# A change to a kernel

A Trainium2 kernel in raw Bass. Each change is traced through the code before it is run; then its result is given, and at the end why.

## The inputs

The reference program's inputs, by name, type and shape:

~~~text
L0_attn_hidden_states: float32 [2, 2048, 256]
L0_attn_Wq: float32 [256, 256]
L0_attn_bq: float32 [256]
L0_attn_Wqa: float32 [256, 16]
L0_attn_bqa: float32 [16]
L0_attn_Wk: float32 [256, 256]
L0_attn_bk: float32 [256]
L0_attn_Wka: float32 [256, 16]
L0_attn_bka: float32 [16]
L0_attn_Wt: float32 [256, 256]
L0_attn_bt: float32 [256]
L0_ffn_norm_weight: float32 [256]
L0_ffn_router_w: float32 [8, 256]
L0_ffn_sw1: float32 [256, 1024]
L0_ffn_sb1: float32 [1024]
L0_ffn_sw2: float32 [1024, 256]
L0_ffn_sb2: float32 [256]
L0_ffn_ew1: float32 [8, 256, 1024]
L0_ffn_eb1: float32 [8, 1024]
L0_ffn_ew2: float32 [8, 1024, 256]
L0_ffn_eb2: float32 [8, 256]
~~~

## The kernel

This version passes the check below. Parts that the changes do not touch are left out, as marked.

~~~python
from contextlib import ExitStack
import numpy as np
import concourse.bass as bass
from concourse import mybir
ALU = mybir.AluOpType
ACT = mybir.ActivationFunctionType
F32 = mybir.dt.float32
F32R = mybir.dt.float32r
I32 = mybir.dt.int32
U32 = mybir.dt.uint32
X = mybir.AxisListType.X
P = 128
D, KD = 256, 2
H, MH = 1024, 8
E = 8
NH = 16
B, S = 2, 2048
T = B * S
NT = T // P
CH = 4
NC = NT // CH
ROWS = {"S": 4, "A": 4, "B": 2, "C": 1}
PATTERN = "ABACABACABCABACABACABCABABC"
NA, NBT, NCT = (PATTERN.count(k) for k in "ABC")
SLOTS = NA + NBT + NCT
# ... lines 26 to 34 stand in the diff
SCALE = float(D // NH) ** -0.5
C_ID, C_TRI, C_ONE = 0, P, 2 * P
C_EYE = 3 * P
C_HM = C_EYE + KD * D
C_IOTA = C_HM + KD * NH
C_SCAN = C_IOTA + NT * E
# ... lines 41 to 49 stand in the diff
A_WQA = 5 * KD * D
A_WKA = A_WQA + KD * 32
A_BQ = A_WKA + KD * 32
A_BK = A_BQ + KD
# ... lines 54 to 57 left out
def build(nc, x, consts, attn, norm, bt, wpack, b1pack, b2pack, out):
    with ExitStack() as ctx:
        def sb(name, shape, dt=F32):
            return ctx.enter_context(nc.sbuf_tensor(name, shape, dt))
        def ps(name, shape):
# ... lines 63 to 76 stand in the diff
        pq = sb("pq", [P, B, KD])
        pk = sb("pk", [P, B, KD])
        small = sb("small", [P, B, 8])
        mrow = sb("mrow", [1, B, 32])
        top = sb("top", [P, 8, NT])
# ... lines 82 to 87 left out
        offs = sb("offs", [P, 3, E])
        edge = sb("edge", [P, 2, E])
        lift = sb("lift", [P, 2, E])
        half_u, whole_u, over = sb("half_u", [P, E]), sb("whole_u", [P, E]), sb("over", [P, E])
# ... lines 92 to 105 stand in the diff
        prob = flat[:, 0:B * 512].rearrange("p (b n) -> p b n", b=B)
        route = flat.rearrange("p (r n) -> p r n", r=8)
        pr, pr2, ra, oh1, oh2, oh = (route[:, i, :].rearrange("p (t e) -> p t e", e=E) for i in range(6))
# ... lines 109 to 117 stand in the diff
            stats = early.enter_context(nc.sbuf_tensor("stats", [P, NT, 6], F32))
            ssum, sdif, sm2, mean, var, vare, rstd, nmr = (
                early.enter_context(nc.sbuf_tensor(name, [P, NT], F32))
                for name in ("ssum", "sdif", "sm2", "mean", "var", "vare", "rstd", "nmr"))
            gk = early.enter_context(nc.sbuf_tensor("gk", [P, KD, B, 32], F32))
            pool_sb = early.enter_context(nc.sbuf_tensor("pool_sb", [P, B, KD, NH], F32))
            dtmp = early.enter_context(nc.sbuf_tensor("dtmp", [P, B, KD, NH], F32))
        xhl = sb("xhl", [P, KD, 2, 512], F32R)
# ... lines 126 to 133 stand in the diff
        ident = cst[:, C_ID:C_ID + P]
        tri = cst[:, C_TRI:C_TRI + P]
        ones = cst[:, C_ONE:C_ONE + P]
        iota = cst[:, C_IOTA:C_IOTA + NT * E].rearrange("p (t e) -> p t e", e=E)
# ... lines 138 to 152 left out
        aq = spare[:, 1, 832:896].rearrange("p (k h) -> p k h", k=KD)
        bk_ = spare[:, 1, 896:1024].rearrange("p (b k h) -> p b k h", b=B, k=KD)
        crow, chi = xin[0:2, 0, 0, 0:D], xin[0:2, 0, 1, 0:D]
# ... lines 156 to 165 stand in the diff
        x_loaded = [sem(f"x_loaded{c}") for c in range(NC)]
        cst_loaded, att_loaded, bt_loaded = sem("cst_loaded"), sem("att_loaded"), sem("bt_loaded")
        raw_loaded = [sem("raw_loaded0"), sem("raw_loaded1")]
        b_loaded = [sem("b_loaded0"), sem("b_loaded1")]
        w_hi = [sem("w1_hi"), sem("w2_hi")]
        w_lo = [sem("w1_lo"), sem("w2_lo")]
# ... lines 172 to 182 stand in the diff
        xnT_ps, xnT_ready = sem("xnT_ps"), sem("xnT_ready")
        fold_ps, fold_sb = sem("fold_ps"), sem("fold_sb")
        rowmax_ready, rowmaxT_ps, headmax_ready = sem("rowmax_ready"), sem("rowmaxT_ps"), sem("headmax_ready")
        max_ps = sem("max_ps")
        score_ps, bias_ready, prob_ready = sem("score_ps"), sem("bias_ready"), sem("prob_ready")
        pooled_div, pooledT_ps = sem("pooled_div"), sem("pooledT_ps")
        rsum_ready, probT_ps, probT_ready = sem("rsum_ready"), sem("probT_ps"), sem("probT_ready")
        pooled_ps, pooled_sb = sem("pooled_ps"), sem("pooled_sb")
        headed_ps, headed_sb = sem("headed_ps"), sem("headed_sb")
        mix_ready, m_ps, m_ready, crow_ready = sem("mix_ready"), sem("m_ps"), sem("m_ready"), sem("crow_ready")
        proj_ps, x1_ready = sem("proj_ps"), sem("x1_ready")
        var2_ready, zscale_ready = sem("var2_ready"), sem("zscale_ready")
        z_even, z_odd, zT_ps, zT_ready = sem("z_even"), sem("z_odd"), sem("zT_ps"), sem("zT_ready")
        nmr2_ready = sem("nmr2_ready")
        logits_sb, lgT_ps = sem("logits_sb"), sem("lgT_ps")
        logits_ps, el_ready, onehot_ready = sem("logits_ps"), sem("el_ready"), sem("onehot_ready")
        rank_ps, routed = sem("rank_ps"), sem("routed")
        up_ps, hid_ready, down_done, out_done = sem("up_ps"), sem("hid_ready"), sem("down_done"), sem("out_done")
        blkT_ps = sem("blkT_ps")
        combined_half = sem("combined_half")
        token_rows = [sem(f"token_rows{r}") for r in range(RING)]
        combined, out_stored = sem("combined"), sem("out_stored")
        kinds = "S" * SA + PATTERN + "S" * SZ
        NG = len(kinds)
        nrow = [ROWS[k] for k in kinds]
        G0 = [sum(2 * r for r in nrow[:g]) for g in range(NG + 1)]
        Q0 = [sum(nrow[:g]) for g in range(NG + 1)]
        use = [min(max(g - SA + 1, 0), SLOTS + 1) for g in range(NG)]
        nth = [kinds[:g].count(kinds[g]) for g in range(NG)]
        slot_of = [nth[g] + {"A": 0, "B": NA, "C": NA + NBT}[kinds[g]] for g in range(SA, SA + SLOTS)]
        unit_of = [{"A": 4 * nth[g], "B": 4 * NA + 2 * nth[g], "C": 4 * NA + 2 * NBT + nth[g]}[kinds[g]]
# ... lines 214 to 219 stand in the diff
            def load_x(c):
                sp.dma_start(x_sb[:, c * CH:(c + 1) * CH, :],
                             x_rows[:, c * CH:(c + 1) * CH, :]).then_inc(x_loaded[c], 16)
            load_x(0)
            load_x(1)
            sp.dma_start(cst[:, :], consts).then_inc(cst_loaded, 16)
            load_x(2)
            load_x(3)
            sp.dma_start(att[:, :], attn).then_inc(att_loaded, 16)
            sp.dma_start(nw[:, :], norm).then_inc(att_loaded, 16)
            for c in range(4, NC):
                load_x(c)
            sp.dma_start(bt_bc[:, :], bt.to_broadcast([P, D])).then_inc(bt_loaded, 16)
            def matrix(u, h, e):
                if not (isinstance(u, int) and u == 0):
                    sp.wait_ge(w_lo[h], u)
                src = wpack[e] if isinstance(e, int) else wpack[bass.ds(e, 1)].rearrange("a p n -> (a p) n")
                sp.dma_start(raw[:, h, :], src[:, h * W2:(h + 1) * W2]).then_inc(raw_loaded[h], 16)
            def biases(u, e):
                if isinstance(e, int):
                    one, two = b1pack[e], b2pack[e:e + 1, :]
                else:
# ... lines 242 to 257 stand in the diff
                if t >= 4 * SA:
                    sp.wait_ge(out_done, Q0[SA + SLOTS] + t - 4 * SA + 2)
                sp.dma_start(out_rows[:, t:t + 2, :], x_sb[:, t:t + 2, :]).then_inc(out_stored, 16)
            def expert_id(j):
                return sp.value_load(eid[0:1, slot_of[j]:slot_of[j] + 1], min_val=0, max_val=E - 1)
            sp.wait_ge(routed, 1)
            e = expert_id(0)
# ... lines 265 to 295 stand in the diff
                store_rows(n)
# ... lines 297 to 308 stand in the diff
                nc.gpsimd.tensor_tensor(rstd[:, a:z], vare[:, a:z], half[:], ALU.pow).then_inc(rstd_ready, 1)
            for c in range(NC):
# ... lines 311 to 348 stand in the diff
            def turn_rows(q):
                pe.wait_ge(xn_even, q + 1)
                pe.wait_ge(xn_odd, q + 1)
# ... lines 352 to 393 left out
            def turn_max(i):
                pe.wait_ge(rowmax_ready, i + 1)
                nc.tensor.transpose(psD[0:1, i % B, 0:P], small[:, i % B, 1:2], ident).then_inc(rowmaxT_ps, 1)
# ... lines 397 to 442 left out
            def project(q):
# ... lines 444 to 450 left out
                for tt in range(2):
                    t = 2 * q + tt
                    dst = psU[:, proj_bank[q], tt * D:(tt + 1) * D]
# ... lines 454 to 539 left out
            router(1)
            def ranks():
                pe.wait_ge(onehot_ready, 1)
# ... lines 543 to 558 stand in the diff
                for j in range(2 * nrow[g]):
                    n = G0[g] + j
# ... lines 561 to 572 stand in the diff
                for q in range(nrow[g]):
                    n = Q0[g] + q
                    if n >= 2:
# ... lines 576 to 592 stand in the diff
                    last = nc.tensor.transpose(psU[:, r, i * P:(i + 1) * P], lgT[:, r, i * P:(i + 1) * P], ident)
                last.then_inc(lgT_ps, 1)
            pe.wait_ge(el_ready, 2)
            for g in range(NG):
# ... lines 597 to 606 stand in the diff
        def _(act):
            copy = ACT.Copy
            def rows_out(q):
                act.wait_ge(xnT_ps, q + 1)
                nc.scalar.activation(xT[:, :, q * 256:(q + 1) * 256],
                                     psT[:, q % 2, :].rearrange("p (k n) -> p k n", k=KD),
                                     copy).then_inc(xnT_ready, 1)
            for c in range(NC):
                act.wait_ge(nmr_ready, c + 1)
                for t in range(c * CH + 1, (c + 1) * CH, 2):
                    nc.scalar.activation(z_sb[:, t, :], x_sb[:, t, :], ACT.Identity, bias=nmr[:, t:t + 1],
                                         scale=rstd[:, t:t + 1]).then_inc(xn_odd, 1)
# ... lines 619 to 621 left out
            def split_hi(h, u, slot):
                act.wait_ge(raw_loaded[h], 16 * (u + 1))
                for half in (slice(0, W2 // 2), slice(W2 // 2, W2)):
                    nc.scalar.activation(whi[:, slot, half], raw[:, h, half], copy).then_inc(w_hi[h], 1)
# ... lines 626 to 630 left out
            def probs_out(i):
                act.wait_ge(probT_ps, i + 1)
                nc.scalar.activation(eT[:, i % B].rearrange("p i g h -> p (i g h)"), psU[:, 2 + i % B, :],
                                     copy).then_inc(probT_ready, 1)
            def pooled_out(i):
                b = i % B
                act.wait_ge(rsum_ready, i + 1)
                nc.scalar.activation(pooled[:, b, :], psD[:, b, C_POOL:C_POOL + D], copy,
                                     scale=small[:, b, 6:7]).then_inc(pooled_div, 1)
            def mix_out(b):
                act.wait_ge(m_ps, b + 1)
                nc.scalar.activation(mt[:, b].rearrange("p k n -> p (k n)"), psU[:, b, :], copy).then_inc(m_ready, 1)
            def z_out(q):
                act.wait_ge(zT_ps, q + 1)
                for k in range(KD):
                    last = nc.scalar.activation(xT[:, k, q * 256:(q + 1) * 256], psT[:, q % 2, k * 256:(k + 1) * 256],
                                                copy, scale=nw[:, k:k + 1])
                last.then_inc(zT_ready, 1)
            def logits_out(r):
                act.wait_ge(logits_ps, r + 1)
                nc.scalar.activation(lgT[:, r, :], psD[:, r, :], copy).then_inc(logits_sb, 1)
# ... lines 652 to 668 left out
            for c in range(NC):
# ... lines 670 to 672 left out
                for t in range(c * CH + 1, (c + 1) * CH, 2):
                    nc.scalar.activation(z_sb[:, t, :], x_sb[:, t, :], ACT.Identity, bias=nmr[:, t:t + 1],
                                         scale=zscale[:, t:t + 1]).then_inc(z_odd, 1)
                z_out(2 * c)
                z_out(2 * c + 1)
                if c == NC // 2:
# ... lines 679 to 692 stand in the diff
                    if n >= 4:
# ... lines 694 to 704 stand in the diff
            for r in range(2):
                act.wait_ge(lgT_ps, r + 1)
                nc.scalar.activation(
                    pr[:, r * 16:(r + 1) * 16, :].rearrange("p (g i) e -> p i g e", g=4),
                    psU[:, r, :].rearrange("p (i g e) -> p i g e", i=4, g=4)[:, :, :, 0:E],
# ... lines 710 to 717 stand in the diff
                    nc.scalar.activation(tot[:], psD[:, 1, NT * E:2 * NT * E].rearrange("p (t e) -> p e t", e=E),
                                         copy).then_inc(rank_read, 1)
                if g + 1 < NG and use[g + 1] > use[g]:
                    u = use[g + 1]
                    act.wait_ge(down_done, Q0[g])
# ... lines 723 to 725 left out
        def _(dve):
            count = [0]
            def link(ins):
                count[0] += 1
                ins.then_inc(dve_step, 1)
                dve.wait_ge(dve_step, count[0])
            V = nc.vector
            def moments(c, rms, ready):
# ... lines 734 to 746 left out
                V.scalar_tensor_tensor(vare[:, a:z], vare[:, a:z], EPS_RMS, var[:, a:z],
                                       ALU.mult, ALU.add).then_inc(ready, 1)
            def normalise(c):
                dve.wait_ge(rstd_ready, c + 1)
                a, z = c * CH, (c + 1) * CH
                V.scalar_tensor_tensor(nmr[:, a:z], mean[:, a:z], -1.0, rstd[:, a:z],
                                       ALU.mult, ALU.mult).then_inc(nmr_ready, 1)
                for t in range(a, z, 2):
                    V.tensor_scalar(z_sb[:, t, :], x_sb[:, t, :], mean[:, t:t + 1], rstd[:, t:t + 1],
                                    ALU.subtract, ALU.mult).then_inc(xn_even, 1)
            def row_max(i):
                dve.wait_ge(score_ps, i + 1)
                V.tensor_reduce(small[:, i % B, 1:2], psU[:, i % B, :], X, ALU.max).then_inc(rowmax_ready, 1)
# ... lines 760 to 842 left out
            def project_chunk(c):
                for q in (2 * c, 2 * c + 1):
                    dve.wait_ge(proj_ps, q + 1)
                    pair = x_sb[:, 2 * q:2 * q + 2, :]
# ... lines 847 to 853 left out
            def normalise_chunk(c):
                dve.wait_ge(zscale_ready, c + 1)
                a, z = c * CH, (c + 1) * CH
                V.scalar_tensor_tensor(nmr[:, a:z], mean[:, a:z], -1.0, zscale[:, a:z],
                                       ALU.mult, ALU.mult).then_inc(nmr2_ready, 1)
                for t in range(a, z, 2):
                    V.tensor_scalar(z_sb[:, t, :], x_sb[:, t, :], mean[:, t:t + 1], zscale[:, t:t + 1],
                                    ALU.subtract, ALU.mult).then_inc(z_even, 1)
# ... lines 862 to 896 left out
            for c in range(4, NC + 1):
                if c < NC:
                    project_chunk(c)
                normalise_chunk(c - 1)
# ... lines 901 to 909 stand in the diff
                    n = G0[g] + j
                    part = slice(j * 512, (j + 1) * 512)
                    dve.wait_ge(hid_ready, n + 1)
                    if nrow[g] < 4:
                        V.tensor_copy(hhi[:, part], hid[:, n % 4, :]).then_inc(hhi_ready, 1)
                        dve.wait_ge(hhi_ready, casts[g] + j + 1)
                    V.tensor_tensor(hlo[:, part], hid[:, n % 4, :], hhi[:, part].bitcast(F32),
                                    ALU.subtract).then_inc(hlo_ready, 1)
# ... lines 918 to 933 stand in the diff
                    V.tensor_tensor(row, acc[:, 0, :], b2[:, u % 2, :], ALU.add).then_inc(half_added, 1)
                dve.wait_ge(half_added, n + 1)
                V.tensor_tensor(row, acc[:, 1, :], row, ALU.add).then_inc(out_done, 1)
            def half_lo(h, u, n):
                half = slice(n * W2 // 2, (n + 1) * W2 // 2)
                slot = (2 * u + h) % 3
# ... lines 940 to 943 left out
            def finish(g):
                u = use[g] + 1
                fresh = g + 1 < NG and use[g + 1] == u
                if g + 1 < NG:
                    turned_lo(g + 1)
                if nrow[g] == 4:
                    out_rows_of(g, 0)
                    if fresh:
                        half_lo(0, u, 0)
                    out_rows_of(g, 1)
                    if fresh:
                        half_lo(0, u, 1)
                    out_rows_of(g, 2)
                    if fresh:
                        half_lo(1, u, 0)
                        half_lo(1, u, 1)
                    out_rows_of(g, 3)
                else:
                    half_lo(0, u, 0)
                    half_lo(0, u, 1)
                    for q in range(nrow[g]):
                        out_rows_of(g, q)
                    half_lo(1, u, 0)
                    half_lo(1, u, 1)
# ... lines 968 to 1043 left out
            def experts_of_slots():
                rho = cst[:, C_RHO:C_RHO + SLOTS * E].rearrange("p (n e) -> p n e", e=E)
                first = 0
                for row, skip in ((0, 0), (1, NA), (2, NA + NBT)):
                    n = SLOTS - skip
                    last = V.tensor_tensor(bcmp[:, first:first + n, :], rho[:, skip:, :],
                                           ends[:, row:row + 1, :].to_broadcast([P, n, E]), ALU.is_ge)
                    first += n
                link(last)
                nB, nC = NBT + NCT, NCT
                four, two, one = slots[:, 0:SLOTS], slots[:, SLOTS:SLOTS + nB], slots[:, SLOTS + nB:SLOTS + nB + nC]
                more, most = slots[:, SLOTS + nB + nC:SLOTS + 2 * nB + nC], slots[:, SLOTS + 2 * nB + nC:SLOTS + 2 * nB + 2 * nC]
                link(V.tensor_reduce(slots[:, 0:first], bcmp, X, ALU.add))
                V.tensor_scalar(more, two, -float(E), None, ALU.add)
                link(V.tensor_scalar(most, one, -float(E), None, ALU.add))
                V.scalar_tensor_tensor(more, four[:, NA:], float(E), more, ALU.is_ge, ALU.mult)
                link(V.scalar_tensor_tensor(most, two[:, NBT:], float(E), most, ALU.is_ge, ALU.mult))
                link(V.tensor_tensor(four[:, NA:], four[:, NA:], more, ALU.add))
# ... lines 1062 to 1076 stand in the diff
                r = n % RING
                dve.wait_ge(token_rows[r], 32 * (n // RING + 1))
                for k in range(2):
                    for i in range(2):
# ... lines 1081 to 1115 stand in the diff
    c[:, C_ID:C_ID + P] = np.eye(P)
    c[:, C_TRI:C_TRI + P] = p[:, None] < p[None, :]
    c[:, C_ONE:C_ONE + P] = 1
# ... lines 1119 to 1121 left out
    c[:, C_IOTA:C_IOTA + NT * E] = np.tile(np.arange(E), NT)
    c[:, C_SCAN:C_SCAN + E * NT] = np.tile(np.arange(NT) > 0, E)
    c[:, C_THR:C_THR + E * MAXU] = np.tile(np.arange(MAXU) * P, E)
# ... lines 1125 to 1133 stand in the diff
    return np.ascontiguousarray(m.reshape(KD, P, -1).transpose(1, 0, 2).reshape(P, -1))
def kernel(**inputs):
    import concourse.bacc as bacc
    from concourse.bass_utils import run_bass_kernel_spmd
    a = {k: np.asarray(v) for k, v in inputs.items()}
    A, F = "L0_attn_", "L0_ffn_"
# ... lines 1140 to 1170 left out
~~~

## The check

Each version is built for the chip and then run in the instruction-level simulator with its race detector on. The run must end, and the outputs must be finite and agree with the reference within bounds. A version can fail by a data race, a semaphore race, a deadlock, NaN or inf, wrong values, a read of memory that it has not written, or a refusal by the build. The simulator fills memory that was never written with NaN and refuses most reads of bytes that still belong to an earlier tile.

## Change 1, to the kernel above

~~~diff
--- before.py
+++ after.py
@@ -26,9 +26,12 @@
 UNITS = 4 * NA + 2 * NBT + NCT
 ROW_B, ROW_C, ROW_END = 4 * NA * P, (4 * NA + 2 * NBT) * P, UNITS * P
 SH = NT // 4
-SA = 6
+SA = 5
 SZ = SH - SA
-DZ = D + 1
+FIND = 2
+CW = 72
+NP = 2 * NT
+PAIRS = 8
 MAXU = T // P
 W2 = KD * H
 EPS_LN, EPS_RMS, EPS_W = 1e-5, 1e-8, 1e-6
@@ -41,9 +44,10 @@
 C_THR = C_SCAN + E * NT
 C_RHO = C_THR + E * MAXU
 C_CUM = C_RHO + SLOTS * E
-C_DEST = C_CUM + 3 * E
-C_SPARE = C_DEST + 2 * NT
-C_HILO = C_SPARE + 1
+C_LANE = C_CUM + 3 * E
+C_TILE = C_LANE + P
+C_ROW = C_TILE + NP
+C_HILO = C_ROW + 1
 C_ALL = C_HILO + 1
 A_WQ, A_WK, A_WT = 0, KD * D, 2 * KD * D
 A_WQT, A_WKT = 3 * KD * D, 4 * KD * D
@@ -63,14 +67,12 @@
             return ctx.enter_context(nc.psum_tensor(name, shape, F32))
         def sem(name):
             return ctx.enter_context(nc.semaphore(name))
-        xs = nc.dram_tensor("expert_in", [ROW_END, DZ], F32).ap()
+        zs = nc.dram_tensor("token_in", [T, D], F32).ap()
         ys = nc.dram_tensor("token_out", [2 * T, D], F32).ap()
         x_sb = sb("x_sb", [P, NT, D])
-        z_rows = sb("z_sb", [P, NT, DZ])
-        z_sb = z_rows[:, :, 0:D]
+        xT = sb("xT", [P, KD, T])
         cst = sb("cst", [P, C_ALL])
         nw = sb("nw", [P, KD])
-        zero = sb("zero", [P, DZ])
         half = sb("half", [P, CH])
         zscale = sb("zscale", [P, NT])
         dred = sb("dred", [P, B, KD])
@@ -92,14 +94,17 @@
         base = sb("base", [P, 4])
         slots = sb("slots", [P, SLOTS + 2 * NBT + 4 * NCT])
         eid = sb("eid", [P, SLOTS], I32)
-        idx = sb("idx", [P, UNITS], U32)
         pos = sb("pos", [P, 2, NT], U32)
+        dst = sb("dst", [P, CW], U32)
+        src = sb("src", [P, CW], U32)
         raw = sb("raw", [P, 2, W2])
         w = sb("w", [P, 3, 2, W2], F32R)
         whi, wlo = w[:, :, 0, :], w[:, :, 1, :]
         b1 = sb("b1", [P, 2, MH])
         b2 = sb("b2", [P, 2, D])
-        xin = sb("xin", [P, 2, 4, DZ])
+        with ExitStack() as routing:
+            lane_hot = routing.enter_context(nc.sbuf_tensor("lane_hot", [P, 2, PAIRS, P], F32R))
+        xin = sb("xin", [P, 2, 4, D])
         fold = sb("fold", [P, 2, B, KD, D])
         gt, mt = fold[:, 0], fold[:, 1]
         flat = fold[:].rearrange("p a b k d -> p (a b k d)")
@@ -109,9 +114,13 @@
         tot, inc = (route[:, i, :].rearrange("p (e t) -> p e t", e=E) for i in (6, 7))
         thr = route[:, 2, :].rearrange("p (e m) -> p e m", e=E)
         bcmp = flat[:, 0:(SLOTS + NBT + 2 * NCT) * E].rearrange("p (n e) -> p n e", e=E)
+        late = flat[:, 4 * NT * E:]
+        place = late[:, 0:2 * NP].rearrange("p (s n) -> p s n", s=2)
+        part = late[:, 2 * NP:4 * NP].bitcast(U32).rearrange("p (s n) -> p s n", s=2)
+        found = late[:, 4 * NP:4 * NP + 3 * CW].rearrange("p (s c) -> p s c", s=3)
         yo = flat[:, 0:4 * D].rearrange("p (r d) -> p r d", r=4)
         with ExitStack() as early:
-            xT = early.enter_context(nc.sbuf_tensor("xT", [P, KD, T], F32))
+            z_sb = early.enter_context(nc.sbuf_tensor("z_sb", [P, NT, D], F32))
             att = early.enter_context(nc.sbuf_tensor("att", [P, A_ALL], F32))
             cpair = early.enter_context(nc.sbuf_tensor("cpair", [2, B, D], F32R))
             one2 = early.enter_context(nc.sbuf_tensor("one2", [2, P], F32R))
@@ -126,8 +135,13 @@
         hid = sb("hid", [P, 4, 512])
         hhi = sb("hhi", [P, MH * 512], F32R)
         hlo = sb("hlo", [P, MH * 512], F32R)
-        RING = 6
-        ring = z_rows[:, 0:4 * RING, 0:D].rearrange("p (r k t) d -> p r k t d", k=2, t=2)
+        RING = 4
+        ring = [xT[:, r // 2, (r % 2) * 4 * D:(r % 2 + 1) * 4 * D].rearrange("p (k t d) -> p k t d", k=2, t=2)
+                for r in range(RING)]
+        spot = w[:, 2].rearrange("p s n -> p (s n)")
+        HOT = PAIRS * CW
+        value_hot = [spot[:, 2 * i * HOT:2 * (i + 1) * HOT].rearrange("p (n s c) -> p n s c", s=2, c=CW) for i in range(2)]
+        unit_hot = [spot[:, (4 + i) * HOT:(5 + i) * HOT].rearrange("p (n c) -> p n c", c=CW) for i in range(2)]
         psT = ps("psT", [P, 2, 512])
         psU = ps("psU", [P, 4, 512])
         psD = ps("psD", [P, 2, 512])
@@ -156,10 +170,10 @@
         lgT = flat[:, 0:1024].rearrange("p (r n) -> p r n", r=2)
         x_rows = x.rearrange("b (t p) d -> p (b t) d", p=P)
         out_rows = out.rearrange("b (t p) d -> p (b t) d", p=P)
-        xs_rows = xs.rearrange("(n p) d -> p n d", p=P)
+        zs_rows = zs.rearrange("(n p) d -> p n d", p=P)
         ys_rows = ys.rearrange("(k n p) d -> k p n d", k=2, p=P)
-        dest = cst[:, C_DEST:C_DEST + 2 * NT].bitcast(I32).rearrange("p (k t o) -> p k t o", k=2, o=1)
-        z_dest = z_rows[:, :, D:DZ].bitcast(I32)
+        lanes = cst[:, C_LANE:C_LANE + P].rearrange("p (o j) -> p o j", o=1)
+        tiles = cst[:, C_TILE:C_TILE + NP].rearrange("p (n o) -> p n o", o=1)
         C_POOL, C_HEAD = 0, D
         C_FOLD = C_HEAD + KD * NH
         C_MAX, C_SUM, C_SB = C_FOLD + KD * 32, C_FOLD + KD * 32 + 1, C_FOLD + KD * 32 + 2
@@ -172,11 +186,12 @@
         xhi_ready, xlo_ready = sem("xhi_ready"), sem("xlo_ready")
         hhi_ready, hlo_ready, rank_read = sem("hhi_ready"), sem("hlo_ready"), sem("rank_read")
         xin_loaded = [sem("xin_loaded0"), sem("xin_loaded1")]
+        z_stored = [sem(f"z_stored{i}") for i in range(3)]
+        unit_hot_ready, lane_hot_ready, value_hot_ready = sem("unit_hot_ready"), sem("lane_hot_ready"), sem("value_hot_ready")
+        found_ps = sem("found_ps")
         y_stored = [sem(f"y_stored{r}") for r in range(4)]
-        idx_ready, dest_ready = sem("idx_ready"), sem("dest_ready")
+        idx_ready = sem("idx_ready")
         half_added, bias_added = sem("half_added"), sem("bias_added")
-        z_scattered = [[sem(f"z_scattered{k}{h}") for h in range(2)] for k in range(2)]
-        zero_made, zero_filled = sem("zero_made"), sem("zero_filled")
         dve_step, pool_step = sem("dve_step"), sem("pool_step")
         var_ready, rstd_ready = sem("var_ready"), sem("rstd_ready")
         nmr_ready, xn_even, xn_odd = sem("nmr_ready"), sem("xn_even"), sem("xn_odd")
@@ -214,6 +229,7 @@
                    for g in range(SA, SA + SLOTS)]
         casts = [sum(2 * nrow[f] for f in range(g) if kinds[f] in "BC") for g in range(NG)]
         QX = Q0[SA + SLOTS] - Q0[SA]
+        rows_of_side = [sum(nrow[SA + i] for i in range(j + 1) if i % 2 == j % 2) for j in range(SLOTS)]
         block = ctx.enter_context(nc.Block())
         @block.sync
         def _(sp):
@@ -242,16 +258,14 @@
                     one, two = b1pack[bass.ds(e, 1)].rearrange("a p n -> (a p) n"), b2pack[bass.ds(e, 1), :]
                 sp.dma_start(b1[:, u % 2, :], one).then_inc(b_loaded[u % 2], 16)
                 sp.dma_start(b2[:, u % 2, :], two.to_broadcast([P, D])).then_inc(b_loaded[u % 2], 16)
-            def expert_rows(j):
-                n = nrow[SA + j]
-                xs_rows = xs[unit_of[j] * P:(unit_of[j] + n) * P, :].rearrange("(n p) d -> p n d", p=P)
-                sp.dma_start(xin[:, j % 2, 0:n, :], xs_rows).then_inc(xin_loaded[j % 2], 16)
             matrix(0, 0, E)
             matrix(0, 1, E)
             biases(0, E)
-            sp.wait_ge(zero_made, 1)
-            xs_zero = xs.rearrange("(n p) d -> p n d", p=P)
-            sp.dma_start(xs_zero, zero[:].rearrange("p (o d) -> p o d", o=1).to_broadcast([P, UNITS, DZ])).then_inc(zero_filled, 16)
+            for c in range(NC):
+                sp.wait_ge(z_even, 2 * (c + 1))
+                sp.wait_ge(z_odd, 2 * (c + 1))
+                sp.dma_start(zs_rows[:, c * CH:(c + 1) * CH, :],
+                             z_sb[:, c * CH:(c + 1) * CH, :]).then_inc(z_stored[0 if c < 2 else 1 if c < 4 else 2], 16)
             def store_rows(n):
                 t = 2 * n
                 sp.wait_ge(combined, 2 * n + 2)
@@ -265,31 +279,26 @@
             matrix(1, 0, e)
             matrix(1, 1, e)
             biases(1, e)
-            for k in range(2):
-                for h in range(2):
-                    sp.wait_ge(z_scattered[k][h], 16 * NT // 2)
-            expert_rows(0)
             for j in range(SLOTS):
                 g, u = SA + j, j + 1
                 if j + 1 < SLOTS:
-                    if j >= 1:
-                        sp.wait_ge(blkT_ps, g)
-                        sp.wait_ge(idx_ready, j)
-                    expert_rows(j + 1)
                     e = expert_id(j + 1)
                 else:
                     e = E
                 matrix(u + 1, 0, e)
                 matrix(u + 1, 1, e)
                 sp.wait_ge(out_done, Q0[g])
+                if j == 0:
+                    sp.wait_ge(bias_added, NC)
                 biases(u + 1, e)
             for r in range(4):
                 sp.wait_ge(y_stored[r], 16 * len(range(r, QX, 4)))
+            sp.wait_ge(xlo_ready, SA)
             for n in range(NT // 2):
                 if n >= RING:
                     sp.wait_ge(combined, 2 * (n - RING) + 2)
                 for k in range(2):
-                    sp.dma_start(ring[:, n % RING, k, :, :], ys_rows[k][:, 2 * n:2 * n + 2, :]).then_inc(token_rows[n % RING], 16)
+                    sp.dma_start(ring[n % RING][:, k, :, :], ys_rows[k][:, 2 * n:2 * n + 2, :]).then_inc(token_rows[n % RING], 16)
                 if n >= RING:
                     store_rows(n - RING)
             for n in range(NT // 2 - RING, NT // 2):
@@ -297,12 +306,8 @@
             sp.wait_ge(out_stored, 16 * NT // 2)
         @block.gpsimd
         def _(pool):
-            nc.gpsimd.memset(zero[:, 0:D], 0.0).then_inc(pool_step, 1)
             nc.gpsimd.memset(half[:], -0.5).then_inc(pool_step, 1)
-            pool.wait_ge(cst_loaded, 16)
-            pool.wait_ge(pool_step, 2)
-            nc.gpsimd.tensor_copy(zero[:, D:DZ].bitcast(I32), cst[:, C_SPARE:C_SPARE + 1].bitcast(I32)).then_inc(zero_made, 1)
-            nc.gpsimd.tensor_copy(z_dest, dest[:, 0]).then_inc(dest_ready, 1)
+            pool.wait_ge(pool_step, 1)
             for c in range(NC):
                 a, z = c * CH, (c + 1) * CH
                 pool.wait_ge(var_ready, c + 1)
@@ -311,38 +316,40 @@
                 a, z = c * CH, (c + 1) * CH
                 pool.wait_ge(var2_ready, c + 1)
                 nc.gpsimd.tensor_tensor(zscale[:, a:z], vare[:, a:z], half[:], ALU.pow).then_inc(zscale_ready, 1)
-            pool.wait_ge(zero_filled, 16)
-            pool.wait_ge(routed, 1)
-            pool.wait_ge(dest_ready, 1)
-            for k in range(2):
-                for t in range(NT):
-                    h, first = divmod(t, NT // 2)
-                    if k == 1 and first == 0:
-                        part = slice(t, t + NT // 2)
-                        pool.wait_ge(z_scattered[0][h], 16 * NT // 2)
-                        nc.gpsimd.tensor_copy(z_dest[:, part], dest[:, 1, part]).then_inc(dest_ready, 1)
-                        pool.wait_ge(dest_ready, 2 + h)
-                    nc.gpsimd.indirect_dma_start(
-                        xs, bass.IndirectOffsetOnAxis(pos[:, k, t:t + 1], 0), z_rows[:, t, :], None
-                    ).then_inc(z_scattered[k][h], 16)
-            def destinations(j):
-                n, y = nrow[SA + j], Q0[SA + j] - Q0[SA]
-                pool.wait_ge(xin_loaded[j % 2], 16 * (j // 2 + 1))
-                nc.gpsimd.tensor_copy(idx[:, y:y + n].rearrange("p (n o) -> p n o", o=1),
-                                      xin[:, j % 2, 0:n, D:DZ].bitcast(U32)).then_inc(idx_ready, 1)
-            destinations(0)
+            pool.wait_ge(b_loaded[0], 32)
+            for c in range(NC):
+                pool.wait_ge(z_even, 2 * (c + 1))
+                pool.wait_ge(z_odd, 2 * (c + 1))
+                rows = x_sb[:, c * CH:(c + 1) * CH, :]
+                nc.gpsimd.tensor_tensor(rows, rows, b2[:, 0:1, :].to_broadcast([P, CH, D]), ALU.add).then_inc(bias_added, 1)
+            def gather(j, q):
+                y = unit_of[j] + q
+                if j >= 2:
+                    pool.wait_ge(blkT_ps, j - 1)
+                nc.gpsimd.indirect_dma_start(
+                    xin[:, j % 2, q, :], None, zs, bass.IndirectOffsetOnAxis(src[:, y:y + 1], 0)
+                ).then_inc(xin_loaded[j % 2], 16)
+            def scatter(j, q):
+                n = Q0[SA + j] - Q0[SA] + q
+                y = unit_of[j] + q
+                pool.wait_ge(out_done, Q0[SA + j] + q + 1)
+                nc.gpsimd.indirect_dma_start(
+                    ys, bass.IndirectOffsetOnAxis(dst[:, y:y + 1], 0), yo[:, n % 4, :], None,
+                    bounds_check=2 * T - 1, oob_is_err=False
+                ).then_inc(y_stored[n % 4], 16)
+            for i in range(3):
+                pool.wait_ge(z_stored[i], (32, 32, 64)[i])
+            pool.wait_ge(idx_ready, 2)
+            for j in range(2):
+                for q in range(nrow[SA + j]):
+                    gather(j, q)
             for j in range(SLOTS):
-                g = SA + j
-                if j + 1 < SLOTS:
-                    destinations(j + 1)
-                pool.wait_ge(idx_ready, j + 1)
-                for q in range(nrow[g]):
-                    y = Q0[g] - Q0[SA] + q
-                    pool.wait_ge(out_done, Q0[g] + q + 1)
-                    nc.gpsimd.indirect_dma_start(
-                        ys, bass.IndirectOffsetOnAxis(idx[:, y:y + 1], 0), yo[:, y % 4, :], None,
-                        bounds_check=2 * T - 1, oob_is_err=False
-                    ).then_inc(y_stored[y % 4], 16)
+                n_in = nrow[SA + j + 2] if j + 2 < SLOTS else 0
+                for q in range(max(n_in, nrow[SA + j])):
+                    if q < n_in:
+                        gather(j + 2, q)
+                    if q < nrow[SA + j]:
+                        scatter(j, q)
         @block.tensor
         def _(pe):
             mm = nc.tensor.matmul
@@ -543,16 +550,22 @@
                 ohf = oh[:].rearrange("p t e -> p (t e)")
                 mm(psD[:, 1, 0:NT * E], tri, ohf, start=True, stop=True)
                 mm(psD[:, 1, NT * E:2 * NT * E], ones, ohf, start=True, stop=True).then_inc(rank_ps, 1)
-            def turn(g):
-                if kinds[g] != "S":
-                    j = g - SA
-                    pe.wait_ge(xin_loaded[j % 2], 16 * (j // 2 + 1))
-                for q in range(nrow[g]):
+            def turn(j):
+                pe.wait_ge(xin_loaded[j % 2], 16 * rows_of_side[j])
+                if j == 0:
+                    pe.wait_ge(idx_ready, 1)
+                for q in range(nrow[SA + j]):
                     for k in range(KD):
-                        src = z_sb[:, 4 * nth[g] + q, k * P:(k + 1) * P] if kinds[g] == "S" else \
-                            xin[:, (g - SA) % 2, q, k * P:(k + 1) * P]
-                        last = nc.tensor.transpose(psT[:, k, q * P:(q + 1) * P], src, ident)
+                        last = nc.tensor.transpose(psT[:, k, q * P:(q + 1) * P], xin[:, j % 2, q, k * P:(k + 1) * P], ident)
                 last.then_inc(blkT_ps, 1)
+            def find(i):
+                pe.wait_ge(lane_hot_ready, i + 1)
+                pe.wait_ge(value_hot_ready, i + 1)
+                for n in range(PAIRS):
+                    last = mm(psT[:, 0, 0:2 * CW], lane_hot[:, i % 2, n, :],
+                              value_hot[i % 2][:, n].rearrange("p s c -> p (s c)"),
+                              start=(i == 0 and n == 0), stop=(i == NP // PAIRS - 1 and n == PAIRS - 1))
+                last.then_inc(found_ps, 1)
             def up(g, slot):
                 pe.wait_ge(xlo_ready, g + 1)
                 rows, per = nrow[g] * P, 4 // nrow[g]
@@ -561,12 +574,12 @@
                     if n >= 4:
                         pe.wait_ge(hid_ready, n - 3)
                     for i in range(per):
-                        dst = psU[:, n % 4, i * rows:(i + 1) * rows]
+                        acc = psU[:, n % 4, i * rows:(i + 1) * rows]
                         for k in range(KD):
                             col = slice(k * H + (j * per + i) * P, k * H + (j * per + i + 1) * P)
-                            mm(dst, whi[:, slot, col], xhl[:, k, 0, 0:rows], start=(k == 0), stop=False)
-                            mm(dst, whi[:, slot, col], xhl[:, k, 1, 0:rows], start=False, stop=False)
-                            last = mm(dst, wlo[:, slot, col], xhl[:, k, 0, 0:rows], start=False, stop=(k == KD - 1))
+                            mm(acc, whi[:, slot, col], xhl[:, k, 0, 0:rows], start=(k == 0), stop=False)
+                            mm(acc, whi[:, slot, col], xhl[:, k, 1, 0:rows], start=False, stop=False)
+                            last = mm(acc, wlo[:, slot, col], xhl[:, k, 0, 0:rows], start=False, stop=(k == KD - 1))
                     last.then_inc(up_ps, 1)
             def down(g, slot):
                 rows = nrow[g] * P
@@ -576,17 +589,17 @@
                         pe.wait_ge(out_done, n - 1)
                     if n == 1:
                         pe.wait_ge(rank_read, 1)
-                    dst = psD[:, n % 2, :].rearrange("p (s n) -> p s n", s=2)
+                    acc = psD[:, n % 2, :].rearrange("p (s n) -> p s n", s=2)
                     for c in range(MH):
                         if q == 0 and c * rows % 512 == 0:
                             pe.wait_ge(hlo_ready, G0[g] + c * rows // 512 + 1)
                         part = slice(c * rows + q * P, c * rows + (q + 1) * P)
                         col = slice(c * D, (c + 1) * D)
-                        mm(dst, hhi[:, part], w[:, slot, :, col], start=(c == 0), stop=False)
-                        last = mm(dst[:, 1, :], hlo[:, part], whi[:, slot, col], start=False, stop=(c == MH - 1))
+                        mm(acc, hhi[:, part], w[:, slot, :, col], start=(c == 0), stop=False)
+                        last = mm(acc[:, 1, :], hlo[:, part], whi[:, slot, col], start=False, stop=(c == MH - 1))
                     last.then_inc(down_done, 1)
-            pe.wait_ge(zT_ready, NT // 2)
-            turn(0)
+                    if g == FIND:
+                        find(2 + q)
             for r in range(2):
                 pe.wait_ge(logits_sb, r + 1)
                 for i in range(4):
@@ -597,10 +610,16 @@
                 u = use[g]
                 pe.wait_ge(w_lo[0], u + 1)
                 up(g, 2 * u % 3)
-                if g + 1 < NG:
-                    turn(g + 1)
+                if 0 <= g + 1 - SA < SLOTS:
+                    turn(g + 1 - SA)
                 if g == 0:
                     ranks()
+                if g == FIND:
+                    find(0)
+                    find(1)
+                if g == FIND + 1:
+                    find(6)
+                    find(7)
                 pe.wait_ge(w_lo[1], u + 1)
                 down(g, (2 * u + 1) % 3)
         @block.scalar
@@ -679,14 +698,30 @@
                     logits_out(0)
             logits_out(1)
             def turned_hi(g):
-                act.wait_ge(blkT_ps, g + 1)
                 rows = nrow[g] * P
-                for k in range(KD):
-                    last = nc.scalar.activation(xhl[:, k, 0, 0:rows], psT[:, k, 0:rows], copy, scale=nw[:, k:k + 1])
+                if kinds[g] == "S":
+                    if g:
+                        act.wait_ge(up_ps, G0[g])
+                    else:
+                        act.wait_ge(z_stored[0], 32)
+                    t = nth[g] * rows
+                    for k in range(KD):
+                        last = nc.scalar.activation(xhl[:, k, 0, :], xT[:, k, t:t + rows], copy)
+                else:
+                    act.wait_ge(blkT_ps, g - SA + 1)
+                    for k in range(KD):
+                        last = nc.scalar.activation(xhl[:, k, 0, 0:rows], psT[:, k, 0:rows], copy, scale=nw[:, k:k + 1])
                 last.then_inc(xhi_ready, 1)
+            def row_values(i):
+                act.wait_ge(unit_hot_ready, i + 1)
+                nc.scalar.activation(value_hot[i % 2][:, :, 0, :], unit_hot[i % 2].bitcast(F32), copy,
+                                     scale=cst[:, C_ROW:C_ROW + 1]).then_inc(value_hot_ready, 1)
             def hidden(g):
                 u, rows, per = use[g], nrow[g] * P, 4 // nrow[g]
                 act.wait_ge(b_loaded[u % 2], 32 * (u // 2 + 1))
+                if g == 0:
+                    act.wait_ge(z_stored[1], 32)
+                    act.wait_ge(z_stored[2], 64)
                 for j in range(2 * nrow[g]):
                     n = G0[g] + j
                     act.wait_ge(up_ps, n + 1)
@@ -694,11 +729,11 @@
                         act.wait_ge(hlo_ready, n - 3)
                     for i in range(per):
                         m = j * per + i
-                        src = psU[:, n % 4, i * rows:(i + 1) * rows]
-                        last = nc.scalar.activation(hid[:, n % 4, i * rows:(i + 1) * rows], src, ACT.Relu,
+                        acc = psU[:, n % 4, i * rows:(i + 1) * rows]
+                        last = nc.scalar.activation(hid[:, n % 4, i * rows:(i + 1) * rows], acc, ACT.Relu,
                                                     bias=b1[:, u % 2, m:m + 1])
                         if rows == 512:
-                            last = nc.scalar.activation(hhi[:, j * 512:(j + 1) * 512], src, ACT.Relu,
+                            last = nc.scalar.activation(hhi[:, j * 512:(j + 1) * 512], acc, ACT.Relu,
                                                         bias=b1[:, u % 2, m:m + 1])
                     last.then_inc(hid_ready, 1)
             turned_hi(0)
@@ -710,8 +745,21 @@
                     ACT.Exp, scale=-1.0).then_inc(el_ready, 1)
             for g in range(NG):
                 hidden(g)
+                if g == FIND:
+                    row_values(2)
                 if g + 1 < NG:
                     turned_hi(g + 1)
+                if g == FIND:
+                    row_values(3)
+                    row_values(4)
+                    row_values(5)
+                if g == FIND - 1:
+                    row_values(0)
+                    row_values(1)
+                if g == FIND + 1:
+                    row_values(6)
+                    row_values(7)
+                    act.wait_ge(found_ps, NP // PAIRS)
                 if g == 0:
                     act.wait_ge(rank_ps, 1)
                     nc.scalar.activation(posm[:], psD[:, 1, 0:NT * E].rearrange("p (t e) -> p e t", e=E), copy)
@@ -901,9 +949,13 @@
             def turned_lo(g):
                 dve.wait_ge(xhi_ready, g + 1)
                 rows = nrow[g] * P
+                t = nth[g] * rows
                 for k in range(KD):
-                    last = V.scalar_tensor_tensor(xhl[:, k, 1, 0:rows], psT[:, k, 0:rows], nw[:, k:k + 1],
-                                                  xhl[:, k, 0, 0:rows].bitcast(F32), ALU.mult, ALU.subtract)
+                    if kinds[g] == "S":
+                        last = V.tensor_tensor(xhl[:, k, 1, :], xT[:, k, t:t + rows], xhl[:, k, 0, :].bitcast(F32), ALU.subtract)
+                    else:
+                        last = V.scalar_tensor_tensor(xhl[:, k, 1, 0:rows], psT[:, k, 0:rows], nw[:, k:k + 1],
+                                                      xhl[:, k, 0, 0:rows].bitcast(F32), ALU.mult, ALU.subtract)
                 last.then_inc(xlo_ready, 1)
             def hidden(g):
                 for j in range(2 * nrow[g]):
@@ -918,16 +970,15 @@
             def out_rows_of(g, q):
                 n, u = Q0[g] + q, use[g]
                 acc = psD[:, n % 2, :].rearrange("p (s n) -> p s n", s=2)
-                dve.wait_ge(b_loaded[u % 2], 32 * (u // 2 + 1))
                 if kinds[g] == "S":
                     row = x_sb[:, 4 * nth[g] + q, :]
-                    V.tensor_tensor(row, row, b2[:, u % 2, :], ALU.add).then_inc(bias_added, 1)
+                    dve.wait_ge(bias_added, nth[g] + 1)
                     dve.wait_ge(down_done, n + 1)
-                    dve.wait_ge(bias_added, 4 * nth[g] + q + 1)
                     V.tensor_tensor(row, acc[:, 0, :], row, ALU.add).then_inc(half_added, 1)
                 else:
                     y = n - Q0[SA]
                     row = yo[:, y % 4, :]
+                    dve.wait_ge(b_loaded[u % 2], 32 * (u // 2 + 1))
                     dve.wait_ge(down_done, n + 1)
                     if y >= 4:
                         dve.wait_ge(y_stored[y % 4], 16 * (y // 4))
@@ -1062,15 +1113,63 @@
                 link(V.tensor_tensor(four[:, NA + NBT:], four[:, NA + NBT:], most, ALU.add))
                 link(V.tensor_scalar(four, four, float(E - 1), None, ALU.min))
                 V.tensor_copy(eid[:], four).then_inc(routed, 1)
+            def lane_and_unit():
+                whole = pos[:].rearrange("p k t -> p (k t)")
+                units, rest = part[:, 0, :], part[:, 1, :]
+                V.tensor_scalar(units, whole, 7, None, ALU.logical_shift_right)
+                link(V.tensor_scalar(rest, whole, P - 1, None, ALU.bitwise_and))
+                V.tensor_copy(place[:, 0, :], units)
+                link(V.tensor_copy(place[:, 1, :], rest))
+            def hot(i):
+                pair = slice(i * PAIRS, (i + 1) * PAIRS)
+                unit, lane = (place[:, s, pair].rearrange("p (n o) -> p n o", o=1) for s in range(2))
+                if i >= 2:
+                    dve.wait_ge(found_ps, i - 1)
+                V.tensor_tensor(unit_hot[i % 2], lanes[:, :, 0:CW].to_broadcast([P, PAIRS, CW]),
+                                unit.to_broadcast([P, PAIRS, CW]), ALU.is_equal).then_inc(unit_hot_ready, 1)
+                V.tensor_tensor(lane_hot[:, i % 2], lanes.to_broadcast([P, PAIRS, P]),
+                                lane.to_broadcast([P, PAIRS, P]), ALU.is_equal)
+                dve.wait_ge(unit_hot_ready, i + 1)
+                V.tensor_tensor(value_hot[i % 2][:, :, 1, :], unit_hot[i % 2].bitcast(F32),
+                                tiles[:, pair].to_broadcast([P, PAIRS, CW]), ALU.mult).then_inc(lane_hot_ready, 1)
+            def rows_of_slots():
+                dve.wait_ge(found_ps, NP // PAIRS)
+                row, tile = psT[:, 0, 0:CW], psT[:, 0, CW:2 * CW]
+                V.tensor_copy(found[:, 0, :], row)
+                link(V.tensor_scalar(found[:, 1, :], row, 0.0, float(2 * T + 1), ALU.is_equal, ALU.mult))
+                link(V.scalar_tensor_tensor(found[:, 2, :], tile, float(P), found[:, 0, :], ALU.mult, ALU.add))
+                V.scalar_tensor_tensor(dst[:], found[:, 2, :], -1.0, found[:, 1, :], ALU.add, ALU.add).then_inc(idx_ready, 1)
+                dve.wait_ge(idx_ready, 1)
+                V.tensor_scalar(src[:], dst[:], T - 1, None, ALU.bitwise_and).then_inc(idx_ready, 1)
             counts()
             out_rows_of(0, 0)
             places()
             out_rows_of(0, 1)
+            experts_of_slots()
+            out_rows_of(0, 2)
             positions()
-            out_rows_of(0, 2)
-            experts_of_slots()
             out_rows_of(0, 3)
-            for g in range(1, SA + SLOTS):
+            hidden(1)
+            lane_and_unit()
+            turned_lo(2)
+            hot(0)
+            out_rows_of(1, 0)
+            out_rows_of(1, 1)
+            hot(1)
+            out_rows_of(1, 2)
+            out_rows_of(1, 3)
+            hidden(2)
+            for q in range(4):
+                hot(2 + q)
+                out_rows_of(2, q)
+                if q == 0:
+                    turned_lo(3)
+            hidden(3)
+            hot(6)
+            hot(7)
+            finish(3)
+            rows_of_slots()
+            for g in range(4, SA + SLOTS):
                 hidden(g)
                 finish(g)
             def combine(n):
@@ -1081,35 +1180,18 @@
                         t = 2 * n + i
                         if k:
                             dve.wait_ge(combined_half, t + 1)
-                        V.scalar_tensor_tensor(x_sb[:, t, :], ring[:, r, k, i, :], top[:, 6 + k, t:t + 1], x_sb[:, t, :],
+                        V.scalar_tensor_tensor(x_sb[:, t, :], ring[r][:, k, i, :], top[:, 6 + k, t:t + 1], x_sb[:, t, :],
                                                ALU.mult, ALU.add).then_inc(combined if k else combined_half, 1)
-            g = SA + SLOTS
-            hidden(g)
-            turned_lo(g + 1)
-            out_rows_of(g, 0)
-            combine(0)
-            out_rows_of(g, 1)
-            combine(1)
-            out_rows_of(g, 2)
-            combine(2)
-            out_rows_of(g, 3)
-            combine(3)
-            g += 1
-            hidden(g)
-            for n in range(4, 8):
-                combine(n)
-            out_rows_of(g, 0)
-            for n in range(8, 10):
-                combine(n)
-            out_rows_of(g, 1)
-            for n in range(10, 12):
-                combine(n)
-            out_rows_of(g, 2)
-            for n in range(12, 14):
-                combine(n)
-            out_rows_of(g, 3)
-            for n in range(14, 16):
-                combine(n)
+            done = 0
+            for g in range(SA + SLOTS, NG):
+                hidden(g)
+                if g + 1 < NG:
+                    turned_lo(g + 1)
+                for q in range(4):
+                    out_rows_of(g, q)
+                    while done < NT // 2 and done < 2 * (4 * (g - SA - SLOTS) + q + 1):
+                        combine(done)
+                        done += 1
 def constants():
     c = np.zeros((P, C_ALL), np.float32)
     p = np.arange(P)
@@ -1125,9 +1207,9 @@
     first = np.concatenate([np.arange(NA) * 4 * P, ROW_B + np.arange(NBT) * 2 * P, ROW_C + np.arange(NCT) * P])
     c[:, C_RHO:C_RHO + SLOTS * E] = np.repeat(first, E)
     c[:, C_CUM:C_CUM + 3 * E] = np.tile(np.arange(E) > 0, 3)
-    token = np.arange(2 * NT)[None, :] * P + p[:, None]
-    c[:, C_DEST:C_DEST + 2 * NT] = token.astype(np.int32).view(np.float32)
-    c[:, C_SPARE] = (2 * T + p).astype(np.int32).view(np.float32)
+    c[:, C_LANE:C_LANE + P] = np.arange(P)
+    c[:, C_TILE:C_TILE + NP] = np.arange(NP)
+    c[:, C_ROW] = p + 1
     c[1, C_HILO] = -1
     return c
 def rows_first(m):
~~~

### Trace

1. The diff, in order.
 - Constants: SA 6→5, so SZ=3; FIND, CW=72, NP=64, PAIRS=8; DZ goes.
 - `cst`: C_DEST and C_SPARE become C_LANE, C_TILE, C_ROW.
 - Buffers: DRAM `zs` replaces `xs`. `xT` persists and `z_sb` moves into `early`. `zero` and `idx` go; `dst`, `src` and `lane_hot` (under `xin`) arrive. `place`, `part` and `found` lie in `flat`; `ring` lies in `xT`, RING 4; the hot arrays lie in `w[:, 2]`.
 - Semaphores: `z_stored`, the `*_hot_ready` set and `found_ps` arrive; `rows_of_side` is new.
 - SP: stores z, drops `expert_rows`, gains waits.
 - Pool: adds bias to `x_sb`, gathers from `zs`, scatters to `ys`.
 - PE: `turn(j)` for slots only, and `find` in psT bank 0.
 - ACT: `turned_hi` for S groups, `row_values`, overlay waits.
 - DVE: `turned_lo`, bias wait, `hot`, `rows_of_slots`, a reordered schedule, a new combine loop.

2. Shapes. PATTERN has 12 A, 8 B and 7 C, so SLOTS=27, UNITS=71 ≤ CW=72 and NG=35. HOT=576; `spot` holds 4096 columns and its views end at 6*576=3456. `late` starts at column 1024 of 2048 and uses 472. SBUF change: about -1028-128-32-284 bytes (zero, z_rows, xin, idx) +576 +512, a shrink.

3. Does `early` overlay new data on z still in use? `z_sb` takes 32 KiB; `xhl` (8), `hid` (8) and `hhi` (16) cover it. `xhl` covers tiles 0–7, chunks 0–1: `z_stored[0]` ≥32 in `turned_hi(0)`. `hid` covers chunks 2–3, `hhi` chunks 4–7: `act.wait_ge(z_stored[1], 32)` and `(z_stored[2], 64)` in `hidden(0)`. Each wait is the full total of its DMAs, as the Trainium skill's DMA page requires. PE's z transposes precede `z_out` by `zT_ps`. Closed.

4. Index mathematics. `find` puts p+1 at (lane, unit) and the pair number n at column CW+unit. dst = n*128+(p+1)-1 = k*T+token. An empty place gives 0-1+8193=8192, past `bounds_check=2*T-1`=8191 and skipped; src = 8192 & 4095 = 0, legal. Accumulation starts only at i=0, n=0 and nothing else uses psT until `turn(0)`, which waits `idx_ready` ≥1, after the linked reads of psT. Values up to 128 times one are exact.

5. Could find deadlock? At g=1 DVE issues hot(0), hot(1); ACT issues row_values(0), (1) after turned_hi(2). At g=2 PE runs up, find(0), find(1). hot(2) waits `found_ps` 1, met by find(0); row_values(2) follows, then find(2) after down row 0, and turned_lo(3) after turned_hi(3). find(5) follows row 3. At g=3 hot(6) needs found_ps 5 and hot(7) needs 6, both issued; find(6), find(7) precede down(3). All progress. `w` slot 2 is next written for u=1 at g=4, after ACT's `act.wait_ge(found_ps, NP // PAIRS)`.

6. Gathers. `xin` overlays `lane_hot`, but the pool waits `idx_ready` 2, which follows all finds. gather(j) for j≥2 waits `blkT_ps` ≥ j-1, so turn(j-2) has read that side. turn(j) waits 16*rows_of_side[j]; no later gather on that side can increment before turn(j) ends. gather(j,q) queues behind scatter(j-2,q-1), whose `out_done` needs only slot j-2. No cycle.

7. Bias. Pool adds `b2[:, 0]` after `b_loaded[0]` ≥32 and both z counts, so the normalising reads of that chunk are over. S rows wait `bias_added` ≥ nth[g]+1, and SP holds biases(2) with `sp.wait_ge(bias_added, NC)`. Closed.

8. Ring. Four pieces cover xT columns 0–2047 of both k, S groups 0–3; SP waits `xlo_ready` ≥5 first. Final S groups use columns 2560 on. Closed.

9. `experts_of_slots` now precedes `positions`, and `bcmp` covers `pr` and part of `pr2`. Whether `positions` reads those is in omitted lines; not counted.

10. The new final loop. SA+SLOTS=32: g=32 has nth 5, tiles 20–23; g=33 has tiles 24–27; g=34 has tiles 28–31. The condition is `done < 2 * (4 * (g - SA - SLOTS) + q + 1)`.
 - g=32: q=0 gives combine(0), (1); q=3 ends at combine(7), tiles 0–15. These S rows are finished.
 - g=33: q=0 gives 8, 9; q=1 gives 10, 11 (tiles 20–23, finished at g=32); q=2 gives 12, 13 (tiles 24–27); q=3 gives 14, 15 (tiles 28–31).
 So combine(13) touches tile 27 before `out_rows_of(33, 3)`, whose row is `x_sb[:, 4*6+3]` = tile 27. The sum commutes, but is the order secured?

11. The neighbours on DVE. The last instruction of combine(13) is k=1, i=1: it writes `x_sb[:, 27, :]` and increments `combined` to 28. Next come `dve.wait_ge(bias_added, 7)`, long met, `dve.wait_ge(down_done, n + 1)`, then `V.tensor_tensor(row, acc[:, 0, :], row, ALU.add)`, which reads and writes tile 27. No DVE wait names `combined`.

12. Can `down_done` order it through PE? For row n (q=3), `down` waits `out_done` ≥ n-1, met by row n-2, tile 25, issued before combine(12). `hlo_ready` is waited only at q==0. So PE can finish row 3 while combine(13) is pending. The `half_added` wait comes after the access. The `combined_half` wait inside combine(13) precedes the writing instruction itself.

13. Does same-queue order suffice? The Trainium skill's VectorE page says the drain between operations does not make a same-engine read-after-write safe; a semaphore or an intervening operation is needed. Here the pair is adjacent. The kernel itself follows this rule with `link`, `half_added` and `combined_half`.

14. Do tiles 28–31 share this? Between combine(15) and g=34's rows, hidden(34) increments `hlo_ready`; PE waits on it before down(34) and DVE waits `down_done`, so completion of later DVE work is established. Tile 26 was finished before combine(12), whose waits cover it. Only tile 27 stays open. In the removed schedule combine(12), (13) covered tiles of the preceding group, and combine(14), (15) came after the last row, so no such pair existed.

15. Weighing: the overlays, index search and gathers close on named waits. The unordered pair on `x_sb` tile 27 is fixed by program order on every schedule and comes near the end of the run. The forecast is a data race reported between the last combine(13) write and the first add of `out_rows_of(33, 3)`; the step 9 reordering is a lesser, unseen risk.

Verdict before the run: it fails with a data race (chance of passing: 15 in 100).

### Result

The version failed with a data race.

~~~text
RaceCondition: Single-core race (core 0)
READ(x_sb) without proper synchronization with prior op WRITE(x_sb) which is DVE instruction #1121, but this READ is only synchronized with DVE instructions through #1119.
Prior Instruction I-10044 : DVE TensorScalarPtr wait:S[combined_half]>=28 out=[dt.float32@x_sb_set+6912:[[8192, 128], [1, 256]]] in=[dt.float32@xT_set+1792:[[8192, 128], [1, 256]], dt.float32@top_set+251:[[256, 128], [1, 1]], dt.float32@x_sb_set+6912:[[8192, 128], [1, 256]]] op0=AluOpType.mult reverse0=False op1=AluOpType.add reverse1=False apply_transpose=False is_tensor_scalar_addr=False is_scalar_tensor_tensor=True is_tensor_tensor_scan=False negate_second_output=False  update:S[combined]++1
Current Instruction I-10047 : DVE TensorTensor wait:S[down_done]>=99 out=[dt.float32@x_sb_set+6912:[[8192, 128], [1, 256]]] in=[dt.float32@psD_set:[[1024, 128], [1, 256]], dt.float32@x_sb_set+6912:[[8192, 128], [1, 256]]] op=AluOpType.add  update:S[half_added]++1
~~~

## Trying a fix

Steps 10 to 13 found it: the write is I-10044, the last one of `combine(13)`, with `combined_half` at 28; the read is I-10047 in `out_rows_of(33, 3)`, behind only `down_done` 99. Offset 6912 is 27*256, tile 27; a wait on `combined` is missing.

~~~diff
--- before.py
+++ after.py
@@ -1193,4 +1193,5 @@
                         combine(done)
                         done += 1
+                    dve.wait_ge(combined, 2 * done)
 def constants():
     c = np.zeros((P, C_ALL), np.float32)
~~~

Each `combine` raises `combined` twice, so after `combine(13)` the wait asks for 28, raised by the racing write itself. The DVE queue issued every counted increment before the wait, so no deadlock arises; later increments follow it. The last `combine` calls and stores, which the stopped run may have left unreached, look ordered by `combined` and `out_done`. The main risk is wrong values behind the race, step 9's reordering included, since its left-out lines cannot be checked. Chance of passing: 84 in 100.

The patched version passed the check.

The run confirms that a wait on `combined` closes the pair on tile 27; nothing ran on a chip. The cause's "behind only `down_done` 99" overlooks `dve.wait_ge(bias_added, nth[g] + 1)`, which does not cover the write either. The patch cures the fault but places twelve waits where one, after q=2 of g=33, is needed. At g=32 and after q=0 and q=1 of g=33 it holds the DVE until a `combine` on tiles that the next row does not touch has completed, and at g=34 its waits are already met.

## Why change 1 failed

Deciding rule, as the race report applies it and as the Trainium skill's VectorE page bears out for adjacent instructions: on an engine other than TensorE, an instruction that reads what an earlier one on its engine wrote needs before it an explicit drain, or a wait that is met only after that write has completed. `combined` had been waited on by SP alone. In the schedule before the change, every row update of a tile came before the `combine` of that tile. That page measures stale reads of a per-partition statistic and of a tile's tail; this pair, a whole row read from its first column, was not run on a chip, so a stale read there is possible but not shown.

The trace in hindsight. The forecast was right. Steps 10 to 13 decided it and hold: the loop count, the two waits that give no order, and the adjacent accesses. Step 9 rested on omitted lines; the patched version leaves that reordering unchanged, so its pass settles the doubt for the simulator. The overlays, index search and gathers of steps 3 to 8 are likewise unchanged in the patched version. Step 6 is wrong that the `out_done` of `scatter(j-2,q-1)` needs only slot j-2: `finish` calls `turned_lo(g + 1)` before its rows, so it also needs the gathers of slot j-1. Those stand earlier in the Pool queue, so there is still no cycle.

To carry over. When, on an engine other than TensorE, a change moves an in-place update to before another same-engine update of the same tile, check that a semaphore raised by the first one's last write, or by a later compute instruction on that engine, is waited on before the second, directly or through another engine's waits, or that an explicit drain stands between the two. Queue order and waits for earlier instructions do not supply that.
